# Replacing bounds-checked indirect scatters with in-range dump rows in the dispatch and combine DRAM buffers

A Trainium2 kernel in raw Bass, reviewed for correctness before it was run.

## The reference

~~~python
import numpy as np
import jax
import jax.numpy as jnp
def _softmax(x, axis=-1):
    return jax.nn.softmax(x, axis=axis)
def _gelu(x):
    return jax.nn.gelu(x, approximate=True)
def _silu(x):
    return jax.nn.silu(x)
def _sigmoid(x):
    return jax.nn.sigmoid(x)
def _layernorm(x, axis=-1, eps=1e-05):
    m = jnp.mean(x, axis=axis, keepdims=True)
    v = jnp.var(x, axis=axis, keepdims=True)
    return (x - m) / jnp.sqrt(v + eps)
def _scatter_add(tgt, idx, src, axis=0):
    return tgt.at[idx].add(src)
def _segment_sum(src, seg, n):
    return jax.ops.segment_sum(src, seg, n)
kernel_name = 'mk_recurrent_d1_jaxref_r4_e20291'
def setup_inputs(seed: int=0):
    np.random.seed(seed)
    _w = jnp.asarray
    def _L0_attn_setup():
        import jax, jax.numpy as jnp
        import numpy as np
        from jax import lax
        B, S, E, SD = (8, 1024, 256, 8)
        def _reference_tuple_inner(x, W_in, b_in, W_g, b_g, W_out, b_out):
            embed_dim = W_in.shape[0]
            combined = jnp.einsum('bse,ec->bsc', x, W_in) + b_in
            embed = combined[..., :embed_dim]
            state_in = combined[..., embed_dim:]
            gate = jax.nn.sigmoid(jnp.einsum('bsc,cd->bsd', combined, W_g) + b_g)
            def step(state, gs):
                g, si = gs
                new = g * state + (1.0 - g) * si
                return (new, new)
            state0 = jnp.zeros((x.shape[0], state_in.shape[-1]), dtype=x.dtype)
            g_t = jnp.moveaxis(gate, 1, 0)
            si_t = jnp.moveaxis(state_in, 1, 0)
            final_state, states = lax.scan(step, state0, (g_t, si_t))
            states = jnp.moveaxis(states, 0, 1)
            out = jnp.einsum('bsc,cd->bsd', jnp.concatenate([embed, states], axis=-1), W_out) + b_out
            return (out, final_state)
        key = jax.random.key(seed)
        ks = jax.random.split(key, 4)
        x = jax.random.normal(ks[0], (B, S, E), dtype=jnp.float32)
        W_in = jax.random.normal(ks[1], (E, E + SD), dtype=jnp.float32) / np.sqrt(E)
        b_in = jnp.zeros((E + SD,), dtype=jnp.float32)
        W_g = jax.random.normal(ks[2], (E + SD, SD), dtype=jnp.float32) / np.sqrt(E + SD)
        b_g = jnp.zeros((SD,), dtype=jnp.float32)
        W_out = jax.random.normal(ks[3], (E + SD, E), dtype=jnp.float32) / np.sqrt(E + SD)
        b_out = jnp.zeros((E,), dtype=jnp.float32)
        return {'x': x, 'W_in': W_in, 'b_in': b_in, 'W_g': W_g, 'b_g': b_g, 'W_out': W_out, 'b_out': b_out}
    _L0_attn_in = _L0_attn_setup()
    def _L0_ffn_setup():
        import jax, jax.numpy as jnp
        import numpy as np
        DIM = 256
        INTER = 256
        E = 32
        K = 4
        G = 8
        LG = 4
        ROUTE_SCALE = 1.0
        CAP_FACTOR = 1.25
        B, S = (4, 512)
        def _gate(xf, wg):
            logits = xf @ wg.T
            scores = jax.nn.softmax(logits, axis=-1)
            sg = scores.reshape(-1, G, E // G)
            group_scores = sg.max(axis=-1)
            _, gtop = jax.lax.top_k(group_scores, LG)
            keep_g = jnp.sum(jax.nn.one_hot(gtop, G, dtype=jnp.float32), axis=1) > 0
            masked = jnp.where(keep_g[:, :, None], sg, -jnp.inf).reshape(-1, E)
            _, idx = jax.lax.top_k(masked, K)
            w = jnp.take_along_axis(scores, idx, axis=1)
            w = w / (w.sum(-1, keepdims=True) + 1e-09) * ROUTE_SCALE
            return (w.astype(xf.dtype), idx)
        def _forward(x, wg, w1, w2, w3, sw1, sw2, sw3):
            shape = x.shape
            xf = x.reshape(-1, DIM)
            N = xf.shape[0]
            cap = max(1, int(CAP_FACTOR * N * K / E))
            w, idx = _gate(xf, wg)
            fe = idx.reshape(-1)
            oh = jax.nn.one_hot(fe, E, dtype=jnp.int32)
            pos = (jnp.cumsum(oh, axis=0) * oh).sum(-1) - 1
            keep = pos < cap
            dest = jnp.where(keep, fe * cap + pos, E * cap)
            tok = jnp.arange(N * K, dtype=jnp.int32) // K
            buf_tok = jnp.full((E * cap + 1,), N, jnp.int32).at[dest].set(tok)[:-1]
            buf_w = jnp.zeros((E * cap + 1,), x.dtype).at[dest].set(w.reshape(-1))[:-1]
            xp = jnp.concatenate([xf, jnp.zeros((1, DIM), x.dtype)], axis=0)
            xe = xp[buf_tok].reshape(E, cap, DIM)
            h = jax.nn.silu(jnp.einsum('ecd,edh->ech', xe, w1)) * jnp.einsum('ecd,edh->ech', xe, w3)
            out = jnp.einsum('ech,ehd->ecd', h, w2) * buf_w.reshape(E, cap, 1)
            y = jnp.zeros((N + 1, DIM), x.dtype).at[buf_tok].add(out.reshape(E * cap, DIM))[:N]
            z = jax.nn.silu(xf @ sw1) * (xf @ sw3) @ sw2
            return (y + z).reshape(shape)
        key = jax.random.key(seed)
        ks = jax.random.split(key, 9)
        sd = DIM ** (-0.5)
        si = INTER ** (-0.5)
        x = jax.random.normal(ks[0], (B, S, DIM), jnp.float32)
        wg = jax.random.normal(ks[1], (E, DIM), jnp.float32) * sd
        w1 = jax.random.normal(ks[2], (E, DIM, INTER), jnp.float32) * sd
        w3 = jax.random.normal(ks[3], (E, DIM, INTER), jnp.float32) * sd
        w2 = jax.random.normal(ks[4], (E, INTER, DIM), jnp.float32) * si
        sw1 = jax.random.normal(ks[5], (DIM, INTER), jnp.float32) * sd
        sw3 = jax.random.normal(ks[6], (DIM, INTER), jnp.float32) * sd
        sw2 = jax.random.normal(ks[7], (INTER, DIM), jnp.float32) * si
        return dict(x=x, wg=wg, w1=w1, w2=w2, w3=w3, sw1=sw1, sw2=sw2, sw3=sw3)
    _L0_ffn_in = _L0_ffn_setup()
    _d = {'L0_attn_x': _L0_attn_in['x'], 'L0_attn_W_in': _L0_attn_in['W_in'], 'L0_attn_b_in': _L0_attn_in['b_in'], 'L0_attn_W_g': _L0_attn_in['W_g'], 'L0_attn_b_g': _L0_attn_in['b_g'], 'L0_attn_W_out': _L0_attn_in['W_out'], 'L0_attn_b_out': _L0_attn_in['b_out'], 'L0_ffn_wg': _L0_ffn_in['wg'], 'L0_ffn_w1': _L0_ffn_in['w1'], 'L0_ffn_w2': _L0_ffn_in['w2'], 'L0_ffn_w3': _L0_ffn_in['w3'], 'L0_ffn_sw1': _L0_ffn_in['sw1'], 'L0_ffn_sw2': _L0_ffn_in['sw2'], 'L0_ffn_sw3': _L0_ffn_in['sw3']}
    _x0 = _d['L0_attn_x']
    _d['L0_attn_x'] = jax.random.normal(jax.random.fold_in(jax.random.key(seed), 1), (4, 2048, 256), dtype=_x0.dtype)
    del _x0
    return _d
def reference(L0_attn_x, L0_attn_W_in, L0_attn_b_in, L0_attn_W_g, L0_attn_b_g, L0_attn_W_out, L0_attn_b_out, L0_ffn_wg, L0_ffn_w1, L0_ffn_w2, L0_ffn_w3, L0_ffn_sw1, L0_ffn_sw2, L0_ffn_sw3):
    def _L0_attn_ref(x, W_in, b_in, W_g, b_g, W_out, b_out):
        import jax, jax.numpy as jnp
        import numpy as np
        from jax import lax
        B, S, E, SD = (8, 1024, 256, 8)
        def _reference_tuple_inner(x, W_in, b_in, W_g, b_g, W_out, b_out):
            embed_dim = W_in.shape[0]
            combined = jnp.einsum('bse,ec->bsc', x, W_in) + b_in
            embed = combined[..., :embed_dim]
            state_in = combined[..., embed_dim:]
            gate = jax.nn.sigmoid(jnp.einsum('bsc,cd->bsd', combined, W_g) + b_g)
            def step(state, gs):
                g, si = gs
                new = g * state + (1.0 - g) * si
                return (new, new)
            state0 = jnp.zeros((x.shape[0], state_in.shape[-1]), dtype=x.dtype)
            g_t = jnp.moveaxis(gate, 1, 0)
            si_t = jnp.moveaxis(state_in, 1, 0)
            final_state, states = lax.scan(step, state0, (g_t, si_t))
            states = jnp.moveaxis(states, 0, 1)
            out = jnp.einsum('bsc,cd->bsd', jnp.concatenate([embed, states], axis=-1), W_out) + b_out
            return (out, final_state)
        return _reference_tuple_inner(x, W_in, b_in, W_g, b_g, W_out, b_out)[0]
    def _L0_ffn_ref(x, wg, w1, w2, w3, sw1, sw2, sw3):
        import jax, jax.numpy as jnp
        import numpy as np
        DIM = 256
        INTER = 256
        E = 32
        K = 4
        G = 8
        LG = 4
        ROUTE_SCALE = 1.0
        CAP_FACTOR = 1.25
        B, S = (4, 512)
        def _gate(xf, wg):
            logits = xf @ wg.T
            scores = jax.nn.softmax(logits, axis=-1)
            sg = scores.reshape(-1, G, E // G)
            group_scores = sg.max(axis=-1)
            _, gtop = jax.lax.top_k(group_scores, LG)
            keep_g = jnp.sum(jax.nn.one_hot(gtop, G, dtype=jnp.float32), axis=1) > 0
            masked = jnp.where(keep_g[:, :, None], sg, -jnp.inf).reshape(-1, E)
            _, idx = jax.lax.top_k(masked, K)
            w = jnp.take_along_axis(scores, idx, axis=1)
            w = w / (w.sum(-1, keepdims=True) + 1e-09) * ROUTE_SCALE
            return (w.astype(xf.dtype), idx)
        def _forward(x, wg, w1, w2, w3, sw1, sw2, sw3):
            shape = x.shape
            xf = x.reshape(-1, DIM)
            N = xf.shape[0]
            cap = max(1, int(CAP_FACTOR * N * K / E))
            w, idx = _gate(xf, wg)
            fe = idx.reshape(-1)
            oh = jax.nn.one_hot(fe, E, dtype=jnp.int32)
            pos = (jnp.cumsum(oh, axis=0) * oh).sum(-1) - 1
            keep = pos < cap
            dest = jnp.where(keep, fe * cap + pos, E * cap)
            tok = jnp.arange(N * K, dtype=jnp.int32) // K
            buf_tok = jnp.full((E * cap + 1,), N, jnp.int32).at[dest].set(tok)[:-1]
            buf_w = jnp.zeros((E * cap + 1,), x.dtype).at[dest].set(w.reshape(-1))[:-1]
            xp = jnp.concatenate([xf, jnp.zeros((1, DIM), x.dtype)], axis=0)
            xe = xp[buf_tok].reshape(E, cap, DIM)
            h = jax.nn.silu(jnp.einsum('ecd,edh->ech', xe, w1)) * jnp.einsum('ecd,edh->ech', xe, w3)
            out = jnp.einsum('ech,ehd->ecd', h, w2) * buf_w.reshape(E, cap, 1)
            y = jnp.zeros((N + 1, DIM), x.dtype).at[buf_tok].add(out.reshape(E * cap, DIM))[:N]
            z = jax.nn.silu(xf @ sw1) * (xf @ sw3) @ sw2
            return (y + z).reshape(shape)
        return _forward(x, wg, w1, w2, w3, sw1, sw2, sw3)
    x = L0_attn_x
    xn = _layernorm(x, axis=-1)
    s = _L0_attn_ref(xn, L0_attn_W_in, L0_attn_b_in, L0_attn_W_g, L0_attn_b_g, L0_attn_W_out, L0_attn_b_out)
    g = _silu(_L0_ffn_ref(xn, L0_ffn_wg, L0_ffn_w1, L0_ffn_w2, L0_ffn_w3, L0_ffn_sw1, L0_ffn_sw2, L0_ffn_sw3))
    x = x + s * g
    return x
_drawn_inputs = setup_inputs
def setup_inputs(seed=0):
    import zlib
    import numpy as np
    out = dict(_drawn_inputs(seed))
    spreads = {'L0_attn_b_in': (0.0, 0.1), 'L0_attn_b_g': (0.0, 0.8), 'L0_attn_b_out': (0.0, 0.1)}
    factors = {'L0_attn_W_g': 3.169}
    for name, (base, spread) in spreads.items():
        noise = np.random.default_rng([zlib.crc32(name.encode()), seed]).standard_normal(out[name].shape)
        drawn = base * np.exp(spread * noise) if base else spread * noise
        out[name] = jnp.asarray(drawn.astype(out[name].dtype))
    for name, factor in factors.items():
        out[name] = (out[name] * factor).astype(out[name].dtype)
    return out
~~~

## The kernel before

This version passed the check below.

Parts that the change does not touch are left out, as marked.

~~~python
import concourse.bass as bass
from concourse import mybir
from contextlib import ExitStack
F32 = mybir.dt.float32
F32R = mybir.dt.float32r
BF16 = mybir.dt.bfloat16
I32 = mybir.dt.int32
U32 = mybir.dt.uint32
ALU = mybir.AluOpType
ACT = mybir.ActivationFunctionType
X = mybir.AxisListType.X
P = 128
D = 256
KD = D // P
B, S = 4, 2048
N = B * S
TILES = N // P
GT = 4
GN = GT * P
GROUPS = N // GN
SD = 8
E = 32
EG = 8
KEEP_GROUPS = 4
K = 4
CAP = int(1.25 * N * K / E)
PAIR = 2 * P
PAIRS = CAP // PAIR - 1
STRIDE = CAP + PAIR
LOGIT_ROW = 64
GATE_COLS = LOGIT_ROW + E
NORM_CHUNKS = ((0,), (1,), (2, 3), (4, 5, 6, 7), (8, 9, 10, 11), (12, 13, 14, 15))
ROW = D + 1 + E
TOK = D
WCOL = D + 1
FAR = 65536.0
CHUNK = 2
CHUNKS = TILES // CHUNK
SLOTS = 4
POOL_ADDS = range(8, CHUNKS - 1, 2)
SOON = 20
STORES_SOON = 8
A_PAIRS = N // PAIR
EPS_LN = 1e-5
EPS_W = 1e-9
MARKER = -8.0
MARK = 8.0
SCATTERS = 16 * GT * K
ALL_SCATTERED = 16 + SCATTERS * (GROUPS // SLOTS)
AHEAD = 2
EARLY = 3
FIRST_SPLITS = (23, 25, 27)
PREFILLS = EARLY * STRIDE // PAIR
NORM_STEPS = 4
ROUTE_STEPS = 32
def build(nc, x, w_in, b_in, w_g, b_g, w_out, b_out, wg, w1, w2, w3, sw1, sw2, sw3, out):
    ctx = ExitStack()
    with ctx:
        def sb(name, shape, dt=F32):
            return ctx.enter_context(nc.sbuf_tensor(name, shape, dt))
        def bank(name):
            return ctx.enter_context(nc.psum_tensor(name, [P, 512], F32))
        def sem(name):
            return ctx.enter_context(nc.semaphore(name))
        slot_rows = nc.dram_tensor("slot_rows", (E * STRIDE, ROW), F32).ap()
        y_dram = nc.dram_tensor("y_sum", (N, D), F32).ap()
        x_flat = x.rearrange("b s c -> (b s) c")
        out_flat = out.rearrange("b s c -> (b s) c")
        x_all = sb("x_all", [P, TILES, D])
        s_all = sb("s_all", [P, TILES, D])
        w_hl = [sb(f"w_hl{n}", [P, 6, KD, D], F32R) for n in range(2)]
        raw = sb("raw", [P, 3, KD * D])
        rows = [sb(f"rows{n}", [P, GT, ROW]) for n in range(SLOTS)]
        xh = sb("xh", [P, KD, GN], F32R)
        xl = sb("xl", [P, KD, GN], F32R)
        act = sb("act", [P, KD * PAIR])
        acth = sb("acth", [P, KD * PAIR], F32R)
        actl = sb("actl", [P, KD * PAIR], F32R)
        yw = sb("yw", [P, 2, D])
        ident = sb("ident", [P, P])
        before = sb("before", [P, P], BF16)
        ones = sb("ones", [P, P], BF16)
        first_row = sb("first_row", [1, E], BF16)
        first_row_f = sb("first_row_f", [P, E])
        row_limit = sb("row_limit", [P, E])
        landed = sb("landed", [1, EARLY * AHEAD * SLOTS], I32)
        token = sb("token", [P, TILES])
        gate_bias = sb("gate_bias", [SD, 1])
        b_in_state = sb("b_in_state", [SD, 1])
        stats = sb("stats", [P, GT, 6])
        mean_var = sb("mean_var", [P, SLOTS * GT, 2])
        sd = sb("sd", [P, SLOTS * GT])
        rstd = sb("rstd", [P, SLOTS * GT])
        shift = sb("shift", [P, SLOTS * GT])
        logits = sb("logits", [P, GT, E])
        ex = sb("ex", [P, GT, E])
        top = sb("top", [P, GT])
        total = sb("total", [P, GT])
        g_max = sb("g_max", [P, GT, EG + 4])
# ... lines 100 to 115 left out
        with ExitStack() as first_phase:
            def sb_first(name, shape, dt=F32R):
                return first_phase.enter_context(nc.sbuf_tensor(name, shape, dt))
# ... lines 119 to 140 left out
        flags_f = logits[0:1, 3, :]
        zero_rows = rows[1][:, 0:2, :]
        row_in = [rows[0][:, 2:4, :], rows[1][:, 2:4, :], rows[2][:, 0:2, :], rows[0][:, 0:2, :], rows[2][:, 2:4, :]]
        y_flat = [yw[:, :, :].rearrange("p t c -> p (t c)")] + [t[:, :] for t in y_more]
        y_out = [flat.rearrange("p (t c) -> p t c", t=2) for flat in y_flat]
# ... lines 146 to 225 left out
        dispatch_ready = sem("dispatch_ready")
        scattered = [sem(f"scattered{n}") for n in range(SLOTS)]
        cnt_ready = sem("cnt_ready")
        count_step = sem("count_step")
# ... lines 230 to 251 left out
        LOADS = 12
# ... lines 253 to 267 left out
        RAW_HOMES, ROW_HOMES, PAIR_HOMES = 2, 6, 11
# ... lines 269 to 337 left out
        def _(sp):
# ... lines 339 to 352 left out
            for g in range(2, 6):
                load_x(g)
            sp.wait_ge(zero_ready, 1)
            with sp.Fori(0, PREFILLS) as n:
                sp.dma_start(slot_rows[bass.ds(n * PAIR, PAIR), :].rearrange("(t p) c -> p t c", p=P),
                             zero_rows).then_inc(prefilled, 16)
            for n, w in enumerate((w1, w3, w2)):
                sp.dma_start(first_raw(n), weight_view(w[0, :, :])).then_inc(first_loaded, 16)
            for g in range(6, GROUPS):
                load_x(g)
            def store_z(q):
                sp.wait_ge(z_ready, 2 * q + 2)
                sp.dma_start(y_dram[bass.ds(q * PAIR, PAIR), :].rearrange("(t p) c -> p t c", p=P),
                             yw[:, :, :]).then_inc(z_stored, 16)
            with sp.Fori(0, A_PAIRS - 2) as q:
# ... lines 368 to 376 left out
            def store_zeros(e):
                n = sp.value_load(n_rows[0:1, bass.ds(e, 1)], min_val=0, max_val=CAP)
                stores = sp.value_load(n_zeros[0:1, bass.ds(e, 1)], min_val=1, max_val=PAIRS)
                with sp.Fori(0, stores) as j:
                    row = nc.s_assert_within(e * STRIDE + n + j * PAIR, 0, E * STRIDE - PAIR,
                                             skip_runtime_bounds_check_because="the last store starts before the "
                                             "fifth pair, or there is one store, behind at most CAP rows")
                    sp.dma_start(slot_rows[bass.ds(row, PAIR), :].rearrange("(t p) c -> p t c", p=P),
                                 zero_rows).then_inc(zeros_stored, 16)
                    sp.reg_add(zeros, zeros, 16)
            taken, transposed = sp.alloc_register("sp_taken"), sp.alloc_register("sp_transposed")
            sp.reg_mov(taken, 0)
            sp.reg_mov(transposed, A_PAIRS)
            def rows_landed(e, j):
                first = (e * AHEAD + max(j - 1, 0)) * SLOTS
                return [sp.value_load(landed[0:1, first + n:first + n + 1], min_val=16 + SCATTERS * (n == 0),
                                      max_val=ALL_SCATTERED) for n in range(SLOTS)]
            def ask_rows(e, j, buf):
                sp.dma_start(row_in[buf], slot_rows[bass.ds(e * STRIDE + j * PAIR, PAIR), :]
                             .rearrange("(t p) c -> p t c", p=P)).then_inc(row_loaded[buf], 16)
            def load_early(e, j, buf, freed=0):
                for n, value in enumerate(rows_landed(e, j)):
                    sp.wait_ge(scattered[n], value)
                if freed:
                    sp.wait_ge(xt_ready, A_PAIRS + freed)
                    sp.wait_ge(meta_taken, freed)
                ask_rows(e, j, buf)
            def load_rows(e, j, buf, zeros_too=False, sooner=0):
                sp.reg_add(taken, taken, 1 + sooner)
                sp.reg_add(transposed, transposed, 1 + sooner)
# ... lines 407 to 410 left out
                sp.wait_ge(meta_taken, this_taken)
                ask_rows(e, j, buf)
            def is_fifth(e):
                return sp.value_load(has_fifth[0:1, bass.ds(e, 1)], min_val=0, max_val=1)
            def section(e):
                fifth = is_fifth(e)
                with sp.If(fifth > 0):
                    load_rows(e, PAIRS, PAIRS - 1)
                    load_rows(e + 1, 0, PAIRS, zeros_too=True)
                with sp.If(fifth < 1):
                    load_rows(e + 1, 0, PAIRS - 1, zeros_too=True)
                for n in range(3):
                    if isinstance(e, int) and e == E - 2:
                        load_raw(e + 2, n, 0)
                    else:
                        load_raw(e + 2, n)
                        if n == 0:
                            store_zeros(e + 2)
                    load_rows(e + 1, n + 1, n)
            sp.wait_ge(counts_ready, 1)
            sp.wait_ge(scattered[0], ALL_SCATTERED)
            load_early(0, 0, 3)
            load_early(0, 1, 0)
            store_z(A_PAIRS - 2)
            sp.wait_ge(scattered[1], ALL_SCATTERED)
            load_early(0, 2, 1)
            sp.wait_ge(state_low, A_PAIRS)
            sp.wait_ge(state_high2, A_PAIRS)
            sp.wait_ge(dispatch_ready, GROUPS)
            sp.wait_ge(late_known, 1)
            for n in range(3):
                load_raw(1, n)
            sp.wait_ge(z_ready, 2 * A_PAIRS)
            sp.dma_start(y_dram[(A_PAIRS - 1) * PAIR:, :].rearrange("(t p) c -> p t c", p=P),
                         last_z[:, :, :]).then_inc(last_z_stored, 16)
            load_early(1, 0, 3, 1)
            load_early(1, 1, 0, 2)
            load_raw(2, 0)
            load_early(1, 2, 1, 3)
            load_raw(2, 1)
            load_early(2, 0, 3, 4)
            load_raw(2, 2)
            load_early(2, 1, 0, 5)
            load_raw(3, 0)
            load_early(2, 2, 1, 6)
            load_raw(3, 1)
            load_raw(3, 2)
            sp.wait_ge(counts_ready, 2)
            sp.wait_ge(zero_ready, 2)
            store_zeros(3)
            sp.wait_ge(scattered[2], ALL_SCATTERED)
            sp.wait_ge(scattered[3], ALL_SCATTERED)
            sp.wait_ge(counts_ready, 3)
            ask_rows(2, 3, 2)
            sp.reg_add(taken, taken, 6)
            sp.reg_add(transposed, transposed, 6)
            with sp.Fori(2, E - 2) as e:
                section(e)
            section(E - 2)
            fifth = is_fifth(E - 1)
            with sp.If(fifth > 0):
                load_rows(E - 1, PAIRS, PAIRS - 1)
                load_rows(0, PAIRS - 1, PAIRS)
            with sp.If(fifth < 1):
                load_rows(0, PAIRS - 1, PAIRS - 1)
            for n in range(3):
                load_raw(E + 1, n, 1)
# ... lines 478 to 491 left out
            def load_y(c):
                sp.dma_start(y_buf(c), y_dram[tail_tokens(c), :].rearrange("(t p) c -> p t c", p=P)
                             ).then_inc(y_loaded[c], 16)
            def store_out(c):
# ... lines 496 to 505 left out
                    sp.wait_ge(wh_ready, 3 * (E + 1) + 6)
                    sp.wait_ge(wl_ready, 3 * (E + 1) + 6)
                elif c == ROW_HOMES:
                    sp.wait_ge(xt_ready, transposed_all)
                    sp.wait_ge(meta_taken, taken_all)
                elif c == PAIR_HOMES:
                    sp.wait_ge(y_ready, taken_all * 2)
                sp.wait_ge(sums_done, sums)
                load_y(c)
            for c in range(STORES_SOON):
                store_out(c)
            sp.wait_ge(sums_done, 2)
            for c in range(SOON, CHUNKS):
                load_y(c)
            for c in range(STORES_SOON, CHUNKS):
                store_out(c)
            sp.wait_ge(out_stored, 16 * CHUNKS)
        @block.gpsimd
        def _(pool):
            pool.memset(ident[:, :], 0.0).then_inc(consts_ready, 1)
            pool.memset(before[:, :], 0.0).then_inc(consts_ready, 1)
            pool.memset(ones[:, :], 1.0).then_inc(consts_ready, 1)
            pool.iota(first_row_f[:, :], [[STRIDE, E]], 0, 0, allow_small_or_imprecise_dtypes=True).then_inc(consts_ready, 1)
            pool.iota(row_limit[:, :], [[STRIDE, E]], CAP, 0, allow_small_or_imprecise_dtypes=True).then_inc(consts_ready, 1)
            pool.iota(token[:, :], [[P, TILES]], 0, 1, allow_small_or_imprecise_dtypes=True).then_inc(consts_ready, 1)
            pool.wait_ge(consts_ready, 6)
            pool.affine_select(out=ident[:, :], in_=ident[:, :], compare_op=ALU.not_equal, fill=1.0, base=0,
                               pattern=[[-1, P]], channel_multiplier=1).then_inc(consts_ready, 1)
            pool.affine_select(out=before[:, :], in_=before[:, :], compare_op=ALU.is_ge, fill=1.0, base=0,
                               pattern=[[-1, P]], channel_multiplier=1).then_inc(consts_ready, 1)
            pool.memset(zero_rows[:, :, 0:TOK], 0.0).then_inc(consts_ready, 1)
            pool.memset(zero_rows[:, :, WCOL:ROW], 0.0).then_inc(consts_ready, 1)
            pool.wait_ge(consts_ready, 10)
            pool.memset(zero_rows[:, :, TOK:TOK + 1], FAR).then_inc(zero_ready, 1)
            slot_bound = pool.to_reg(E * STRIDE - 1)
            token_bound = pool.to_reg(N - 1)
            def hold(sm, value):
                pool.wait_ge(sm, value)
                pool.sem_inc(held, 1)
            for n in range(SLOTS):
                pool.dma_start(primer[0:1, :], wg[n:n + 1, 0:1]).then_inc(scattered[n], 16)
                pool.wait_ge(scattered[n], 16)
            pool.wait_ge(prefilled, 16 * PREFILLS)
            count = PairCounter(pool, "pool")
            def add_pair(buf, fifth=False):
                p = count.now()
                for t in range(2):
                    hold(y_ready, 2 * p + t + 3)
                    pool.indirect_dma_start(
                        y_dram, bass.IndirectOffsetOnAxis(y_idx[:, buf, t:t + 1], 0), y_out[buf][:, t, :], None,
                        bounds_check=token_bound, oob_is_err=False, compute_op=ALU.add).then_inc(added[buf], 16)
                count.next(PAIRS if fifth else 0)
            for g in range(GROUPS):
                slot = g % SLOTS
                hold(dispatch_ready, g + 1)
                for t in range(GT):
                    if t == 1:
                        hold(actl_ready, 2 * (2 * g + 2))
                    elif t == 2 and g < GROUPS - 1:
                        hold(h3_ready, 2 * g + 3)
                    elif t == 3 and g < GROUPS - 1:
                        hold(actl_ready, 2 * (2 * g + 3))
                    elif t == 3:
                        pool.wait_ge(z_stored, 16 * (A_PAIRS - 1))
                        pool.wait_ge(last_z_stored, 16)
                        add_pair(0)
                    for k in range(K):
                        if k == K // 2:
                            if t == 0:
                                hold(acth_ready, 2 * (2 * g + 2))
                            elif t == 1 and g < GROUPS - 1:
                                hold(lg_taken, 2 * g + 4)
                            elif t == 2 and g < GROUPS - 1:
                                hold(acth_ready, 2 * (2 * g + 3))
                            elif t == 3 and g < GROUPS - 2:
                                hold(lg_taken, 2 * g + 5)
                        pool.indirect_dma_start(
                            slot_rows, bass.IndirectOffsetOnAxis(dest_idx[slot][:, t, k:k + 1], 0),
                            rows[slot][:, t, :], None, bounds_check=slot_bound, oob_is_err=False
                        ).then_inc(scattered[slot], 16)
            def all_added(e):
                for slot in range(PAIRS):
                    pool.wait_ge(added[slot], adds_done(e, slot))
                pool.wait_ge(added[PAIRS], fifth_adds(count.fifths_now()))
            def section(e, w_slot):
                def body(slot):
                    add_pair(slot, slot == PAIRS)
                    if slot == 0:
                        all_added(e)
                slots(pool, count, body)
            add_pair(1)
            add_pair(2)
            for n in range(EARLY):
                pool.wait_ge(added[n], 32)
            add_pair(3)
            add_pair(PAIRS)
            pool.wait_ge(counts_ready, 3)
            count.load_flags()
            expert_loop(pool, section)
            fifth_of_0, fifth_of_1 = count.flag_behind(0), count.flag_behind(1)
            add_pair(0)
            all_added(E)
            pool.sem_inc(sums_done, 1)
            with pool.If(fifth_of_0 > 0):
                add_pair(PAIRS, True)
            add_pair(1)
            pool.wait_ge(added[1], adds_done(E + 1, 1))
            hold(added[PAIRS], fifth_adds(count.fifths_now()))
            with pool.If(fifth_of_1 > 0):
                add_pair(PAIRS, True)
            add_pair(2)
            pool.wait_ge(added[2], adds_done(E + 1, 2))
            pool.wait_ge(added[PAIRS], fifth_adds(count.fifths_now()))
            pool.sem_inc(sums_done, 1)
            for c in POOL_ADDS:
                pool.wait_ge(gated, c + 1)
                nc.gpsimd.tensor_tensor(s_all[:, tail_tiles(c), :], s_all[:, tail_tiles(c), :],
                                        x_all[:, tail_tiles(c), :], ALU.add).then_inc(out_ready_pool, 1)
        @block.tensor
        def _(pe):
# ... lines 626 to 647 left out
            for m in range(KD):
                for j in range(KD):
                    mm(yb[:, m * SD:m * SD + SD], s_wint[:, j, m * P:m * P + P], s_wg[:, j, :], start=(j == 0), stop=False)
                mm(yb[:, m * SD:m * SD + SD], s_wint8[:, m * P:m * P + P], s_wg8, start=False, stop=True)
            for j in range(KD):
                mm(gb[0:SD, 0:1], s_wg[:, j, :], s_bin[:, j:j + 1], start=(j == 0), stop=False)
            mm(gb[0:SD, 0:1], s_wg8, b_in_state[:, :], start=False, stop=True)
            for j in range(KD):
                mm(ls[0][0:1, 0:D], s_bin[:, j:j + 1], s_wout[:, j, :], start=(j == 0), stop=False)
            mm(ls[0][0:1, 0:D], s_one, s_bout, start=False, stop=True).then_inc(setup_pe, 1)
            def transposes(rows_t):
                for k in range(KD):
# ... lines 660 to 694 left out
            def positions(g):
# ... lines 696 to 699 left out
                for t in range(GT):
                    mm(pos[:, t, :], before[:, :], chosen[:, t, :], start=True, stop=False)
                    for u in range(t):
                        mm(pos[:, t, :], ones[:, :], chosen[:, u, :], start=False, stop=False)
                    mm(pos[:, t, :], ones[:, :], seen[:, :], start=False, stop=False)
                    ins = mm(pos[:, t, :], ones[0:1, :], first_row[:, :], start=False, stop=True)
                ins.then_inc(pos_ready, 1)
            def s_inputs(p):
# ... lines 708 to 717 left out
            def add_states(p, i):
                pe.wait_ge(state_high2, p + 1)
                pe.wait_ge(state_low, p + 1)
                for t in range(2):
                    cols = slice(i * PAIR + t * P, i * PAIR + t * P + P)
                    mm(ls[t][:, 0:D], state_hl[:, cols], wo[:, :], start=False, stop=True).then_inc(ls_ready, 1)
            def transpose_tokens(p):
                pe.wait_ge(xn_ready, 2 * p + 2)
                if p > 0:
                    pe.wait_ge(xh_ready, p)
                    pe.wait_ge(xl_ready, p)
                    pe.wait_ge(lg_taken, p)
                transposes(rows[p // 2 % SLOTS][:, p % 2 * 2:p % 2 * 2 + 2, :])
            def gate_inputs(p):
                pe.wait_ge(xh_ready, p + 1)
# ... lines 733 to 757 left out
            for p in range(A_PAIRS):
# ... lines 759 to 765 left out
                def meanwhile():
# ... lines 767 to 772 left out
                    if p == A_PAIRS - 2:
                        pe.wait_ge(seen_ready, GROUPS)
                        pe.wait_ge(pos_taken, GROUPS - 1)
                        mm(cnt_early, ones[:, 0:1], seen_early[:, 1:GROUPS, :].rearrange("p g e -> p (g e)"),
                           start=True, stop=True).then_inc(cnt_ready, 1)
                    if p == A_PAIRS - 1:
                        pe.wait_ge(counts_ready, 1)
# ... lines 780 to 784 left out
            count = PairCounter(pe, "pe")
            def look_ahead(q, buf, fills):
                pe.wait_ge(row_loaded[buf], fills * 16)
                pe.wait_ge(xh_ready, q + A_PAIRS)
                pe.wait_ge(xl_ready, q + A_PAIRS)
# ... lines 790 to 795 left out
            pe.wait_ge(pos_taken, GROUPS)
            mm(cnt, ones[:, :], seen[:, :], start=True, stop=True).then_inc(cnt_ready, 1)
            def pair(w_slot, next_buf, next_fill, w_before, split=None):
                q = count.now()
# ... lines 800 to 845 left out
        def _(sc):
# ... lines 847 to 853 left out
            sc.dma_start(s_bin, b_in[0:D].rearrange("(k p) -> p k", p=P),
                           allow_slow_non_contiguous=True).then_inc(small_loaded, 16)
            sc.dma_start(b_in_state[:, :], b_in[D:D + SD].rearrange("(p a) -> p a", a=1)).then_inc(small_loaded, 16)
            sc.dma_start(s_bg, b_g.rearrange("(p a) -> p a", a=1)).then_inc(small_loaded, 16)
# ... lines 858 to 862 left out
            def normalise(g, tiles):
                slot = g % SLOTS
                sc.wait_ge(norm_ready, norm_chunk(g) + 1)
                if g >= SLOTS:
                    sc.wait_ge(scattered[slot], g // SLOTS * SCATTERS + 16)
                elif g == 1:
                    sc.wait_ge(prefilled, 16 * PREFILLS)
# ... lines 870 to 1038 left out
        def _(ve):
# ... lines 1040 to 1070 left out
            def variances(chunk):
                cols = norm_cols(chunk)
                ve.wait_ge(mean_ready, (NORM_CHUNKS[chunk][-1] + 1) * GT)
                v.tensor_scalar(sd[:, cols], mean_var[:, cols, 1], EPS_LN, None, ALU.add).then_inc(var_ready, 1)
            def norm_link(ins, value):
                ins.then_inc(norm_step, 1)
# ... lines 1077 to 1112 left out
            ve.wait_ge(setup_pe, 3)
            done(v.tensor_scalar(gate_bias[:, :], gb[0:SD, 0:1], s_bg, 0.5, ALU.add, ALU.mult))
            ve.wait_ge(setup_act, 6)
            done(v.tensor_tensor(wgl[:, :, 0:SD], yb[:, 0:KD * SD].rearrange("p (k c) -> p k c", k=KD),
# ... lines 1117 to 1140 left out
            def recurrence(p, i, starts):
                ve.wait_ge(gate_ready, p + 1)
                v.scalar_tensor_tensor(omg, gb[32:32 + SD, 0:PAIR], b_in_state[:, :], omg, ALU.add, ALU.mult
                                       ).then_inc(gated_in, 1)
                if not is_zero(p):
# ... lines 1146 to 1150 left out
                v.tensor_tensor_scan(states[:, region(i)], gate, omg, 0.0 if starts else states[:, before:before + 1],
                                     ALU.mult, ALU.add).then_inc(states_ready, 1)
            def states_low(p, i):
                ve.wait_ge(state_high, p + 1)
# ... lines 1155 to 1161 left out
            def route_unlinked(g, ins):
                step[0] += 1
                ins.then_inc(route_step, 1)
            def over(ap, shape):
                return ap.to_broadcast(shape)
            def route_centre(g):
                assert step[0] in (0, ROUTE_STEPS), step[0]
                step[0] = 0
                ve.wait_ge(lg_taken, 2 * g + 2)
                route_link(g, v.reduce_max(top[:, :], logits[:, :, :], X))
                v.tensor_tensor(ex[:, :, :], logits[:, :, :], over(top[:, :].unsqueeze(2), [P, GT, E]), ALU.subtract
                                ).then_inc(centred, 1)
            def route_groups(g, slot):
# ... lines 1175 to 1182 left out
                step[0] += GT
                v.tensor_copy(rows[slot][:, :, TOK], token[:, g * GT:g * GT + GT])
            def mark_best(g, marked, values, best):
                settled(route_step, g * ROUTE_STEPS + step[0])
# ... lines 1187 to 1191 left out
            def route_experts(g):
                mark_best(g, g_marked, g_max, g_top)
                route_link(g, v.tensor_scalar(g_keep[:, :, :], g_marked[:, :, 0:EG], MARK, -4.0, ALU.is_lt, ALU.mult))
                route_unlinked(g, v.tensor_tensor(masked[:, :, 0:E].rearrange("p t (g e) -> p t g e", g=EG),
                                                  ex[:, :, :].rearrange("p t (g e) -> p t g e", g=EG),
                                                  over(g_keep[:, :, :].unsqueeze(3), [P, GT, EG, E // EG]), ALU.add))
            def route_chosen(g):
                settled(route_step, g * ROUTE_STEPS + step[0])
# ... lines 1200 to 1204 left out
            def route_weights(g, slot):
                ve.wait_ge(chosen_ready, g + 1)
                route_link(g, v.tensor_tensor(sel[:, :, :], ex[:, :, :], chosen[:, :, :], ALU.mult))
                route_link(g, v.reduce_sum(sel_sum[:, :], sel[:, :, :], X))
                route_link(g, v.scalar_tensor_tensor(sel_sum[:, :], total[:, :], EPS_W, sel_sum[:, :], ALU.mult, ALU.add))
                route_link(g, v.reciprocal(sel_sum[:, :], sel_sum[:, :]))
                v.tensor_tensor(rows[slot][:, :, WCOL:ROW], sel[:, :, :],
                                over(sel_sum[:, :].unsqueeze(2), [P, GT, E]), ALU.mult).then_inc(route_step, 1)
                step[0] += 1
            def route_place(g):
                ve.wait_ge(pos_ready, g + 1)
                route_link(g, v.tensor_tensor(dest[:, :, :], pos, over(row_limit[:, :].unsqueeze(1), [P, GT, E]),
                                              ALU.is_ge))
                v.scalar_tensor_tensor(dest[:, :, :], dest[:, :, :], FAR, pos, ALU.mult, ALU.add).then_inc(pos_taken, 1)
                with nc.allow_low_precision(reason="small whole numbers"):
                    route_unlinked(g, v.reduce_sum(seen_new[:, :], chosen[:, :, :].rearrange("p t e -> p e t"), X))
                ve.wait_ge(pos_taken, g + 1)
                route_unlinked(g, v.scalar_tensor_tensor(dest[:, :, :], dest[:, :, :], 1.0, chosen[:, :, :],
                                                         ALU.add, ALU.mult))
            def route_send(g, slot):
                settled(route_step, g * ROUTE_STEPS + step[0])
                for t in range(GT):
                    v.max(dest_top[:, t, :], dest[:, t, :]).then_inc(route_step, 1)
                step[0] += GT
                ve.wait_ge(route_step, g * ROUTE_STEPS + step[0])
                v.tensor_scalar(dest_idx[slot][:, :, :], dest_top[:, :, 0:K], -1.0, None, ALU.add
                                ).then_inc(dispatch_ready, 1)
                if g < GROUPS - 1:
                    v.tensor_tensor(seen_early[:, g + 1, :], seen_early[:, g, :], seen_new[:, 0:EARLY], ALU.add)
                v.tensor_tensor(seen[:, :], seen[:, :], seen_new[:, :], ALU.add).then_inc(seen_ready, 1)
                assert step[0] == ROUTE_STEPS, step[0]
            steps = [0]
            def count_link(ins):
                steps[0] += 1
                ins.then_inc(count_step, 1)
                ve.wait_ge(count_step, steps[0])
            def count_early():
                ve.wait_ge(cnt_ready, 1)
                for j in range(AHEAD):
                    dst = needed.rearrange("p (e j g) -> p j e g", e=EARLY, j=AHEAD)[:, j, :, 1:GROUPS]
                    count_link(v.tensor_scalar(dst, cnt_early.rearrange("p (g e) -> p e g", e=EARLY),
                                               float(PAIR * (j + 2)), None, ALU.is_lt))
                count_link(v.reduce_sum(needed_sum.rearrange("p (j n) -> p j n", n=SLOTS),
                                        needed.rearrange("p (j m n) -> p j n m", m=GROUPS // SLOTS, n=SLOTS), X))
                v.tensor_scalar(landed[:, :], needed_sum, float(SCATTERS), 16.0, ALU.mult, ALU.add
                                ).then_inc(counts_ready, 1)
            def mark_late():
                first, second = (needed[:, (e * AHEAD + 1) * GROUPS + 1:(e * AHEAD + 2) * GROUPS] for e in range(2))
                count_link(v.tensor_tensor(first, first, second, ALU.mult))
                v.tensor_scalar(last_sums[:, 0:GROUPS - 1], first, -1.0, 2.0, ALU.mult, ALU.add).then_inc(late_known, 1)
            def zeros_again():
                ve.wait_ge(scattered[1], ALL_SCATTERED)
                v.memset(zero_rows[:, :, 0:TOK], 0.0)
                v.memset(zero_rows[:, :, WCOL:ROW], 0.0)
                v.memset(zero_rows[:, :, TOK:TOK + 1], FAR).then_inc(zero_ready, 1)
            def count_rows():
                ve.wait_ge(cnt_ready, 2)
                count_link(v.tensor_scalar(counts, cnt, float(CAP), None, ALU.min))
                count_link(v.tensor_scalar(n_zeros_f, counts, float(PAIR), 1.0, ALU.is_lt, ALU.add))
                for m in range(2, PAIRS):
                    count_link(v.tensor_scalar(n_tmp, counts, float(PAIR * m), None, ALU.is_lt))
                    count_link(v.tensor_tensor(n_zeros_f, n_zeros_f, n_tmp, ALU.add))
                count_link(v.tensor_copy(n_rows[:, :], counts[0:1, :]))
                v.tensor_copy(n_zeros[:, :], n_zeros_f[0:1, :]).then_inc(counts_ready, 1)
            def count_fifths():
                count_link(v.tensor_scalar(flags_f, counts[0:1, :], float(PAIR * PAIRS), None, ALU.is_gt))
                count_link(v.tensor_copy(has_fifth, flags_f))
                width = 1
                while width < E // 2:
                    cols = E - 2 * width + 1
                    count_link(v.scalar_tensor_tensor(flags_f[:, 0:cols], flags_f[:, width:width + cols],
                                                      float(2 ** width), flags_f[:, 0:cols], ALU.mult, ALU.add))
                    width *= 2
                v.tensor_copy(flags[:, :], flags_f).then_inc(counts_ready, 1)
            xlow(0, region(0))
            split_low(w_hl[1], 1)
            norm_prepare(1)
            norm_finish(1)
            recurrence(0, 0, True)
            statistics(2)
            states_low(0, 0)
            statistics(3)
            variances(2)
            for p in range(A_PAIRS):
                g, i = divmod(p, 2)
                slot = g % SLOTS
                has_next = p < A_PAIRS - 1
                if i == 0 and g in (3, 7, 11):
# ... lines 1293 to 1340 left out
            count = PairCounter(ve, "dve")
            def take_meta(q, buf, fills):
                ve.wait_ge(row_loaded[buf], fills * 16)
                v.tensor_copy(meta[:, bass.ds(q % 4, 1), :, :].rearrange("p a t c -> p (a t) c"),
                              row_in[buf][:, :, TOK:ROW]).then_inc(meta_taken, 1)
            def take_y_before(q, e, buf, uses, z=None):
                ve.wait_ge(down_ready, q + A_PAIRS)
                if z is not None:
                    ve.wait_ge(*z)
                if not is_zero(uses):
                    ve.wait_ge(added[buf], uses)
                for t in range(2):
                    m = meta[:, bass.ds((q + 3) % 4, 1), t, :].rearrange("p a c -> p (a c)")
                    v.tensor_copy(y_idx[:, buf, t:t + 1], m[:, 0:1])
                    v.tensor_scalar(y_out[buf][:, t, :], yb[:, t * D:t * D + D], m[:, bass.ds(e + 1, 1)], None,
                                    ALU.mult).then_inc(y_ready, 1)
            take_meta(0, PAIRS - 1, 1)
# ... lines 1358 to 1386 left out
            count_rows()
            pair(0, 1, None, splits=(0,), w_next=1, split=7, after_down=True)
            pair(1, 1, (0, 0, 0, (z_stored, 16 * (A_PAIRS - 1))), splits=(1,), w_next=1, split=7)
            zeros_again()
            pair(3, 2, (0, 1, 0), splits=(2,), w_next=1, split=7)
            pair(0, 2, (0, 2, 0), splits=(0,), w_next=0, split=10, after_down=True)
            count_fifths()
            pair(1, 2, (1, 3, 0), splits=(1,), w_next=0, split=10)
# ... lines 1395 to 1398 left out
            pair(0, next_fills(E, 0), (E - 1, 0, adds_before(E, 0)), splits=(2,), w_next=1, split=E * 3 + 7,
                 after_down=True, at_once=(0, 1))
            with ve.If(count.flag_behind(0) > 0):
                pair(1, next_fills(E, 1), (0, PAIRS, fifth_adds(count.fifths_now())), slot=PAIRS)
# ... lines 1403 to 1406 left out
            for c in range(CHUNKS):
# ... lines 1408 to 1410 left out
                if c not in POOL_ADDS:
                    ve.wait_ge(gated, c + 1)
                    v.tensor_tensor(res, res, x_all[:, tail_tiles(c), :], ALU.add).then_inc(out_ready, 1)
SETUP_ACT = 8
SETUP_DVE = 8
DVE_CONSTS = 11
_INS = ["L0_attn_x", "L0_attn_W_in", "L0_attn_b_in", "L0_attn_W_g", "L0_attn_b_g", "L0_attn_W_out", "L0_attn_b_out",
        "L0_ffn_wg", "L0_ffn_w1", "L0_ffn_w2", "L0_ffn_w3", "L0_ffn_sw1", "L0_ffn_sw2", "L0_ffn_sw3"]
def kernel(**inputs):
# ... lines 1420 to 1424 left out
    for name in _INS:
        a = np.ascontiguousarray(inputs[name])
        arrays[name] = a
        args.append(nc.dram_tensor(name, a.shape, mybir.dt.from_np(a.dtype), kind="ExternalInput").ap())
    out = nc.dram_tensor("out", (B, S, D), F32, kind="ExternalOutput").ap()
# ... lines 1430 to 1433 left out
~~~

## The change

The change drops the bounds check from the dispatch scatters and the combine accumulations, so that every index names a real DRAM row. `slot_rows` grows to hold the rows that capacity drops, which sit `FAR` above their positions. `y_sum` grows by `P` rows above `FAR` for padding rows. Padding rows now carry `FAR` plus their partition instead of one shared `FAR`, so the 128 destinations of one accumulating DMA stay distinct.

~~~diff
--- before.py
+++ after.py
@@ -61,10 +61,10 @@
         def bank(name):
             return ctx.enter_context(nc.psum_tensor(name, [P, 512], F32))
         def sem(name):
             return ctx.enter_context(nc.semaphore(name))
-        slot_rows = nc.dram_tensor("slot_rows", (E * STRIDE, ROW), F32).ap()
-        y_dram = nc.dram_tensor("y_sum", (N, D), F32).ap()
+        slot_rows = nc.dram_tensor("slot_rows", (int(FAR) + E * STRIDE + N, ROW), F32).ap()
+        y_dram = nc.dram_tensor("y_sum", (int(FAR) + P, D), F32).ap()
         x_flat = x.rearrange("b s c -> (b s) c")
         out_flat = out.rearrange("b s c -> (b s) c")
         x_all = sb("x_all", [P, TILES, D])
         s_all = sb("s_all", [P, TILES, D])
@@ -440,9 +440,9 @@
             sp.wait_ge(late_known, 1)
             for n in range(3):
                 load_raw(1, n)
             sp.wait_ge(z_ready, 2 * A_PAIRS)
-            sp.dma_start(y_dram[(A_PAIRS - 1) * PAIR:, :].rearrange("(t p) c -> p t c", p=P),
+            sp.dma_start(y_dram[(A_PAIRS - 1) * PAIR:N, :].rearrange("(t p) c -> p t c", p=P),
                          last_z[:, :, :]).then_inc(last_z_stored, 16)
             load_early(1, 0, 3, 1)
             load_early(1, 1, 0, 2)
             load_raw(2, 0)
@@ -535,11 +535,10 @@
                                pattern=[[-1, P]], channel_multiplier=1).then_inc(consts_ready, 1)
             pool.memset(zero_rows[:, :, 0:TOK], 0.0).then_inc(consts_ready, 1)
             pool.memset(zero_rows[:, :, WCOL:ROW], 0.0).then_inc(consts_ready, 1)
             pool.wait_ge(consts_ready, 10)
-            pool.memset(zero_rows[:, :, TOK:TOK + 1], FAR).then_inc(zero_ready, 1)
-            slot_bound = pool.to_reg(E * STRIDE - 1)
-            token_bound = pool.to_reg(N - 1)
+            pool.iota(zero_rows[:, :, TOK:TOK + 1], [[0, 2]], int(FAR), 1, allow_small_or_imprecise_dtypes=True
+                      ).then_inc(zero_ready, 1)
             def hold(sm, value):
                 pool.wait_ge(sm, value)
                 pool.sem_inc(held, 1)
             for n in range(SLOTS):
@@ -552,9 +551,9 @@
                 for t in range(2):
                     hold(y_ready, 2 * p + t + 3)
                     pool.indirect_dma_start(
                         y_dram, bass.IndirectOffsetOnAxis(y_idx[:, buf, t:t + 1], 0), y_out[buf][:, t, :], None,
-                        bounds_check=token_bound, oob_is_err=False, compute_op=ALU.add).then_inc(added[buf], 16)
+                        compute_op=ALU.add).then_inc(added[buf], 16)
                 count.next(PAIRS if fifth else 0)
             for g in range(GROUPS):
                 slot = g % SLOTS
                 hold(dispatch_ready, g + 1)
@@ -580,10 +579,9 @@
                             elif t == 3 and g < GROUPS - 2:
                                 hold(lg_taken, 2 * g + 5)
                         pool.indirect_dma_start(
                             slot_rows, bass.IndirectOffsetOnAxis(dest_idx[slot][:, t, k:k + 1], 0),
-                            rows[slot][:, t, :], None, bounds_check=slot_bound, oob_is_err=False
-                        ).then_inc(scattered[slot], 16)
+                            rows[slot][:, t, :], None).then_inc(scattered[slot], 16)
             def all_added(e):
                 for slot in range(PAIRS):
                     pool.wait_ge(added[slot], adds_done(e, slot))
                 pool.wait_ge(added[PAIRS], fifth_adds(count.fifths_now()))
@@ -1255,9 +1253,9 @@
             def zeros_again():
                 ve.wait_ge(scattered[1], ALL_SCATTERED)
                 v.memset(zero_rows[:, :, 0:TOK], 0.0)
                 v.memset(zero_rows[:, :, WCOL:ROW], 0.0)
-                v.memset(zero_rows[:, :, TOK:TOK + 1], FAR).then_inc(zero_ready, 1)
+                v.tensor_scalar(zero_rows[:, :, TOK], over(token[:, 0:1], [P, 2]), FAR, None, ALU.add).then_inc(zero_ready, 1)
             def count_rows():
                 ve.wait_ge(cnt_ready, 2)
                 count_link(v.tensor_scalar(counts, cnt, float(CAP), None, ALU.min))
                 count_link(v.tensor_scalar(n_zeros_f, counts, float(PAIR), 1.0, ALU.is_lt, ALU.add))
~~~

## The check

The check is the build for the chip, then a run in the instruction-level simulator with its race detector on. The run must end, and the outputs must be finite and agree with the reference within bounds. The ways it can end:

A. it passes
B. a data race: two accesses to the same memory (SBUF, PSUM or DRAM) that nothing orders, a PSUM bank conflict among them
C. a semaphore race: a wait that different increments can meet, or an increment or clear that is not ordered with a wait and can change what the wait sees
D. deadlock or hang: instructions wait on each other for ever, whether the build finds the cycle, the simulator stops, or the run times out
E. NaN or inf turns up in an output or on the way
F. wrong values: finite, but they differ from the reference by more than the check allows
G. a read of memory that was never written or still holds another tile's data, or an access out of bounds
H. the build refuses the kernel: no space, an operand or instruction that the hardware rules do not allow, or a check of the builder such as low-precision accumulation
I. the chip stops the program with an error

## The review, before the run

Constants: CAP = 1280, PAIR = 256, PAIRS = 4, STRIDE = 1536, E*STRIDE = 49152, N = 8192, FAR = 65536.

**Dispatch indices.** `pos` is at most 31*1536 + 8191. A dropped row adds FAR, so the largest index is 121343. `slot_rows` now has 65536 + 49152 + 8192 = 122880 rows, so every index is in range. All values are exact in fp32. Kept rows end below 49152 and cannot meet dropped ones. Dropped rows of two experts overlap only if one expert gets more than 2816 tokens, against a mean of 1024. Nothing reads the dump area of `slot_rows`. Four experts are marked per token, so `dest_top` minus 1 should not be negative.

**Other uses of the larger tensors.** The open-ended `y_dram[(A_PAIRS - 1) * PAIR:, :]` would have become a wrong shape and is now bounded by `N`. The visible `store_z`, `load_y` and `ask_rows` slices name explicit rows. The tensors take about 142 MB and 67 MB, which HBM holds.

**Padding index.** `pool.iota(zero_rows[:, :, TOK:TOK + 1], [[0, 2]], int(FAR), 1, ...)` gives FAR + p for both halves. It keeps the wait on `consts_ready` and the `zero_ready` increment. The output is [P, 2, 1] against a one-entry pattern; the element counts agree, with a small risk that the builder wants equal shapes. In `zeros_again`, `token[:, 0:1]` holds p, so adding FAR gives the same values. `over` is defined earlier in the same function, and the `scattered[1]` wait still guards the overwrite.

**Uniqueness inside one DMA.** `store_zeros` starts at row n, so padding rows carry FAR + 0..127 cyclically. Any 128 consecutive rows hold distinct values. The prefilled experts 0 to 2 use aligned stores and are distinct too. The largest index, FAR + 127, fits FAR + P rows.

**Least trusted place: the dump rows of `y_dram`, on two counts.**

First, overlap between DMAs. `add_pair` issues t = 0 and t = 1 with only `hold(y_ready, 2 * p + t + 3)` between them, which does not wait for the first add to land.
- At n = 850, pair 3 has padding from row 850. The t = 0 half names FAR + 0..45, and the t = 1 half names FAR + 46..127 and then FAR + 0..45 again.
- A fifth pair with n between 1025 and 1151 overlaps the same way. Such counts are near certain.
- The bounds check used to discard these rows. `all_added` separates experts, not the two halves. A FAR + p + 128*t index with PAIR dump rows would have kept the halves apart.
- The Trainium skill's page "DMA: Bandwidth & Descriptors" says unordered accumulates on the same bytes lose updates, even on one ring. The lost values are discarded here, but a detector that follows actual indirect rows could report them.

Second, nothing initialises rows FAR..FAR+127 of `y_dram`. `compute_op=ALU.add` reads the destination, so NaN plus 0 is written back as NaN. `tail_tokens(c)` stays below N, so that NaN never reaches `out`. It matters only if the simulator checks the operands of an accumulating DMA.

**Evidence on the detector.** The passing version already keeps several indirect DMAs in flight on one tensor. Its early loads read `slot_rows` while other scatters run. The detector therefore does not treat an indirect DMA as touching the whole tensor; it either follows rows or leaves these DMAs out. The code shown does not settle which.

**Semaphores.** Increment counts on `scattered`, `added` and `zero_ready` are unchanged, and no wait was removed. Removing the two bound registers has no other visible user.

**Numerics.** Real token rows get the same additions as before, and padding only touches dump rows. The output should be unchanged if the run ends.

Chances: A 0.42, B 0.26, C 0.01, D 0.01, E 0.16, F 0.02, G 0.06, H 0.05, I 0.01.

Forecast: A

## The result

The version failed with a data race.

~~~text
RaceCondition: Single-core race (core 0)
READ(y_sum) without proper synchronization with prior op WRITE(y_sum) that updates added0 to 80, but this READ only waited on added0 >= 64. Both are SDMA packets (numbered per (queue, engine) ring, over the whole run, in the order their producers registered them): prior is packet #280 on SWDGE queue 0 (qPoolDynamic) engine 0; current is packet #281 on SWDGE queue 0 (qPoolDynamic) engine 0: same ring (engine 0), but no packet from #280 up to (not including) #281 carries DMB, and a bit on the later packet itself orders nothing before it. Remedy: DMB on the earlier packet (or one between them) if [cut]
Prior Instruction I-2570 :  PL DMACopy out=[dt.float32@y_sum_set:[[256, 65664], [1, 256]]] in=[dt.float32@yw_set:[[512, 128], [1, 256]], dt.uint32@y_idx_set:[[10, 128], [1, 1]], R[Pool_last_index_2568]] queue=qPoolDynamic mode=Copy oob_is_err=True cce_op=AluOpType.add single_packet=False ant_dge_precooked=False  update:S[added0]+=16
Current Instruction I-2577 :  PL DMACopy out=[dt.float32@y_sum_set:[[256, 65664], [1, 256]]] in=[dt.float32@yw_set+256:[[512, 128], [1, 256]], dt.uint32@y_idx_set+1:[[10, 128], [1, 1]], R[Pool_last_index_2575]] queue=qPoolDynamic mode=Copy oob_is_err=True cce_op=AluOpType.add single_packet=False ant_dge_precooked=False  update:S[added0]+=16
~~~

## The repair

A later version passed the same check. Against the failing version:

~~~diff
--- before.py
+++ after.py
@@ -57,19 +57,19 @@
     ctx = ExitStack()
     with ctx:
         def sb(name, shape, dt=F32):
             return ctx.enter_context(nc.sbuf_tensor(name, shape, dt))
         def bank(name):
             return ctx.enter_context(nc.psum_tensor(name, [P, 512], F32))
         def sem(name):
             return ctx.enter_context(nc.semaphore(name))
         slot_rows = nc.dram_tensor("slot_rows", (int(FAR) + E * STRIDE + N, ROW), F32).ap()
-        y_dram = nc.dram_tensor("y_sum", (int(FAR) + P, D), F32).ap()
+        y_dram = nc.dram_tensor("y_sum", (int(FAR) + 2 * P, D), F32).ap()
         x_flat = x.rearrange("b s c -> (b s) c")
         out_flat = out.rearrange("b s c -> (b s) c")
         x_all = sb("x_all", [P, TILES, D])
         s_all = sb("s_all", [P, TILES, D])
         w_hl = [sb(f"w_hl{n}", [P, 6, KD, D], F32R) for n in range(2)]
         raw = sb("raw", [P, 3, KD * D])
         rows = [sb(f"rows{n}", [P, GT, ROW]) for n in range(SLOTS)]
         xh = sb("xh", [P, KD, GN], F32R)
         xl = sb("xl", [P, KD, GN], F32R)
@@ -530,19 +530,19 @@
             pool.iota(token[:, :], [[P, TILES]], 0, 1, allow_small_or_imprecise_dtypes=True).then_inc(consts_ready, 1)
             pool.wait_ge(consts_ready, 6)
             pool.affine_select(out=ident[:, :], in_=ident[:, :], compare_op=ALU.not_equal, fill=1.0, base=0,
                                pattern=[[-1, P]], channel_multiplier=1).then_inc(consts_ready, 1)
             pool.affine_select(out=before[:, :], in_=before[:, :], compare_op=ALU.is_ge, fill=1.0, base=0,
                                pattern=[[-1, P]], channel_multiplier=1).then_inc(consts_ready, 1)
             pool.memset(zero_rows[:, :, 0:TOK], 0.0).then_inc(consts_ready, 1)
             pool.memset(zero_rows[:, :, WCOL:ROW], 0.0).then_inc(consts_ready, 1)
             pool.wait_ge(consts_ready, 10)
-            pool.iota(zero_rows[:, :, TOK:TOK + 1], [[0, 2]], int(FAR), 1, allow_small_or_imprecise_dtypes=True
+            pool.iota(zero_rows[:, :, TOK:TOK + 1], [[P, 2]], int(FAR), 1, allow_small_or_imprecise_dtypes=True
                       ).then_inc(zero_ready, 1)
             def hold(sm, value):
                 pool.wait_ge(sm, value)
                 pool.sem_inc(held, 1)
             for n in range(SLOTS):
                 pool.dma_start(primer[0:1, :], wg[n:n + 1, 0:1]).then_inc(scattered[n], 16)
                 pool.wait_ge(scattered[n], 16)
             pool.wait_ge(prefilled, 16 * PREFILLS)
             count = PairCounter(pool, "pool")
@@ -1248,19 +1248,19 @@
                                 ).then_inc(counts_ready, 1)
             def mark_late():
                 first, second = (needed[:, (e * AHEAD + 1) * GROUPS + 1:(e * AHEAD + 2) * GROUPS] for e in range(2))
                 count_link(v.tensor_tensor(first, first, second, ALU.mult))
                 v.tensor_scalar(last_sums[:, 0:GROUPS - 1], first, -1.0, 2.0, ALU.mult, ALU.add).then_inc(late_known, 1)
             def zeros_again():
                 ve.wait_ge(scattered[1], ALL_SCATTERED)
                 v.memset(zero_rows[:, :, 0:TOK], 0.0)
                 v.memset(zero_rows[:, :, WCOL:ROW], 0.0)
-                v.tensor_scalar(zero_rows[:, :, TOK], over(token[:, 0:1], [P, 2]), FAR, None, ALU.add).then_inc(zero_ready, 1)
+                v.tensor_scalar(zero_rows[:, :, TOK], token[:, 0:2], FAR, None, ALU.add).then_inc(zero_ready, 1)
             def count_rows():
                 ve.wait_ge(cnt_ready, 2)
                 count_link(v.tensor_scalar(counts, cnt, float(CAP), None, ALU.min))
                 count_link(v.tensor_scalar(n_zeros_f, counts, float(PAIR), 1.0, ALU.is_lt, ALU.add))
                 for m in range(2, PAIRS):
                     count_link(v.tensor_scalar(n_tmp, counts, float(PAIR * m), None, ALU.is_lt))
                     count_link(v.tensor_tensor(n_zeros_f, n_zeros_f, n_tmp, ALU.add))
                 count_link(v.tensor_copy(n_rows[:, :], counts[0:1, :]))
                 v.tensor_copy(n_zeros[:, :], n_zeros_f[0:1, :]).then_inc(counts_ready, 1)
~~~

## Which parts matter

Each of these was run through the same check:

- only the part of the repair at lines 66 to 66 (from `y_dram = nc.dram_tensor("y_sum", (int(FAR) + P, D), F32).ap()`) of the failing version: failed with a data race, as before
- only the part of the repair at lines 1257 to 1257 (from `v.tensor_scalar(zero_rows[:, :, TOK], over(token[:, 0:1], [P, 2]), FAR`) of the failing version: failed with a data race, as before
- the repair without its part at lines 539 to 539 (from `pool.iota(zero_rows[:, :, TOK:TOK + 1], [[0, 2]], int(FAR), 1, allow_s`) of the failing version: failed with a data race, as before
- the repair without its part at lines 1257 to 1257 (from `v.tensor_scalar(zero_rows[:, :, TOK], over(token[:, 0:1], [P, 2]), FAR`) of the failing version: failed with a data race, as before

## Why

**The fault.** `add_pair` issues two accumulating scatters into `y_dram`, one for t = 0 and one for t = 1. Between them stands only `hold(y_ready, 2 * p + t + 3)`, which waits for the Vector engine's product and not for the first scatter to land. That is safe only while the two halves name different rows. Real rows do, because a token occurs at most once in an expert. The change brought in padding rows that do not.

`pool.iota(zero_rows[:, :, TOK:TOK + 1], [[0, 2]], int(FAR), 1, ...)` writes FAR + p into both halves of the 256-row zero block. `v.tensor_scalar(zero_rows[:, :, TOK], over(token[:, 0:1], [P, 2]), FAR, ...)` writes the same again for later experts. Padding indices therefore repeat every 128 rows, and the two halves of a pair lie 128 rows apart. Whenever partition p is padding in both halves, both name the same dump row.

With 850 tokens and zeros stored from row 850, the last regular pair covers rows 768 to 1023. Its t = 0 half names FAR + 0..45 from partitions 82 to 127. Its t = 1 half names FAR + 46..127, then FAR + 0..45 again from those same partitions.

Before the change every padding row carried FAR, and `bounds_check=token_bound, oob_is_err=False` dropped it.

**The message.** The prior DMA reads `yw_set` with index `y_idx_set`. The current one reads `yw_set+256` with `y_idx_set+1`. They are t = 0 and t = 1 of one `add_pair(0)`. Each such call adds 32 to `added[0]`, so the update to 80 = 5 × 16 is the first half of the third call on buffer 0. The second half had waited only for 64. Both packets are on engine 0's ring, which fits the equal partitions. The two earlier calls on buffer 0 have the same missing wait and are not the ones reported, which fits a detector that compares the rows actually named. The repair, which changes only index values and the tensor's size and passes, points the same way.

**The repair.** `[[P, 2]]` gives FAR + p + 128·t for the prefilled rows. `token[:, 0:2]` plus FAR gives the same in `zeros_again`, because `token` was filled with step P. Indices now repeat only every 256 rows, so one 256-row pair names each dump row at most once. This is a cure for the two halves: they no longer touch the same bytes.

The runs show that both value changes are needed. Without the iota part the check still fails with a data race: the prefill, which covers experts 0 to 2, still stores colliding rows. Without the `tensor_scalar` part it also fails; by the code, that is through the rows stored from `store_zeros(3)` on.

Growing `y_sum` to `int(FAR) + 2 * P` does nothing by itself (the run with only that part fails as before). By arithmetic it is needed for indices up to FAR + 255, now that the message shows `oob_is_err=True`. The repair without it was not run.

The enlarged `slot_rows` and the `:N` bound on the last z store play no part in the fault.

**Not settled.** Which expert the reported pair belongs to depends on lines left out. An expert with fewer than 768 rows would have padding in two pairs, which would name the same dump rows even after the repair; whether left-out waits order those, the printed code and runs do not show.

## On a chip

Probably no harm to the output. The Trainium skill's page on DMA says that unordered accumulates into the same bytes can lose updates, so dump rows could come out wrong, but the plain stores and loads of `y_dram` cover token rows only, as far as shown, and padding adds nothing to token rows. This rests on that page and the code; no chip run is shown.

## The review in hindsight

The review named the cause and chose another letter. It quoted the missing wait, worked the n = 850 overlap correctly, called such counts "near certain" and even gave the index form that the repair uses. It then stopped at: "it either follows rows or leaves these DMAs out. The code shown does not settle which."

That is true of the code, but nothing shown supported putting weight on a detector that ignores accumulating scatters. The code itself treats such overlap as something to order. `all_added(e)` waits on every `added` semaphore between experts, where one token can recur, and inside an expert the kernel relies on distinct tokens. The change broke exactly that reliance, and the DMA page the review cited calls such overlap a hazard. An overlap shown with numbers, with a race detector on, should have led to B.

The second worry, an accumulate into rows never written, drew 0.16 for E. The repaired version still accumulates into unwritten dump rows and passes, so that did not matter to this check.

The other findings stand: the index ranges, the `:N` bound and the unchanged increment counts.

## What to carry to other kernels

When a change replaces discarded out-of-bounds indices with real dump rows, treat those rows as shared memory: every pair of DMAs in flight together must name disjoint ones. Making the indices unique inside one DMA is not enough; count the period of the index against the span of all DMAs that no wait separates. Change every place that writes the padding index, and size the buffer for the new largest one. That nothing uses the rows' values does not stop the race detector from reporting them; here, as the message puts it, the access reported is the accumulate's own READ of its destination.
